# A change to a kernel

A Trainium2 kernel in Tile for eight cores. Each change is traced through the code before it is run; then its result is given, and at the end why.

## The inputs

From the reference program:

~~~python
kernel_name = 'mk_prb_d1_jaxref_r8_0d6f52'
_drawn_inputs = setup_float32
def setup_float32(seed: int=0):
    np.random.seed(seed)
    _w = jnp.asarray
    def _L0_attn_setup():
        import jax, jax.numpy as jnp
        import numpy as np
        DIM_IN, DIM_K, DIM_V, N_QUERY = (128, 128, 128, 8)
        def _kaiming_uniform(key, shape):
            fan_in = shape[-2] if len(shape) > 1 else shape[-1]
            gain = 1.0 / np.sqrt(3.0)
            bound = gain * np.sqrt(3.0 / fan_in)
            return jax.random.uniform(key, shape, jnp.float32, -bound, bound)
        key = jax.random.key(0)
        kx, kq, kk, kv, ko = jax.random.split(key, 5)
        x = jax.random.normal(kx, (4, 256, DIM_IN), dtype=jnp.float32)
        proj_q = _kaiming_uniform(kq, (N_QUERY, DIM_IN, DIM_K))
        proj_k = _kaiming_uniform(kk, (DIM_IN, DIM_K))
        proj_v = _kaiming_uniform(kv, (DIM_IN, DIM_V))
        proj_o = _kaiming_uniform(ko, (N_QUERY, DIM_IN, DIM_V))
        return {'x': x, 'proj_q': proj_q, 'proj_k': proj_k, 'proj_v': proj_v, 'proj_o': proj_o}
    _L0_attn_in = _L0_attn_setup()
    def _L0_ffn_setup():
        import jax, jax.numpy as jnp
        import numpy as np
        A, M, H = (4, 128, 128)
        E, N = (8, 512)
        key = jax.random.key(0)
        kx, k1, k2 = jax.random.split(key, 3)
        x = jax.random.normal(kx, (A, M, H), dtype=jnp.float32)
        w1 = jax.random.normal(k1, (E, H, N), dtype=jnp.float32) * 0.02
        w2 = jax.random.normal(k2, (E, N, H), dtype=jnp.float32) * 0.02
        return {'x': x, 'w1': w1, 'w2': w2}
    _L0_ffn_in = _L0_ffn_setup()
    _d = {'L0_attn_x': _L0_attn_in['x'], 'L0_attn_proj_q': _L0_attn_in['proj_q'], 'L0_attn_proj_k': _L0_attn_in['proj_k'], 'L0_attn_proj_v': _L0_attn_in['proj_v'], 'L0_attn_proj_o': _L0_attn_in['proj_o'], 'L0_ffn_w1': _L0_ffn_in['w1'], 'L0_ffn_w2': _L0_ffn_in['w2']}
    _x0 = _d['L0_attn_x']
    _d['L0_attn_x'] = jax.random.normal(jax.random.fold_in(jax.random.key(0), 1), (8, 1024, 128), dtype=_x0.dtype)
    del _x0
    return _d
def setup_float32(seed=0):
    import zlib
    import numpy as np
    out = dict(_drawn_inputs(seed))
    spreads = {}
    factors = {}
    for name, (base, spread) in spreads.items():
        noise = np.random.default_rng([zlib.crc32(name.encode()), seed]).standard_normal(out[name].shape)
        drawn = base * np.exp(spread * noise) if base else spread * noise
        out[name] = jnp.asarray(drawn.astype(out[name].dtype))
    for name, factor in factors.items():
        out[name] = (out[name] * factor).astype(out[name].dtype)
    return out
def setup_inputs():
    return {k: jnp.asarray(v).astype(jnp.bfloat16) for k, v in setup_float32(0).items()}
~~~

## The kernel

This version passes the check below.

~~~python
from contextlib import ExitStack
import concourse.bass as bass
from concourse import mybir
from concourse.libnrt import PhysicalAddress, get_dma_mask_from_physical, logical_to_physical_core_id
from concourse.masks import make_identity
BF = mybir.dt.bfloat16
F32 = mybir.dt.float32
ACT = mybir.ActivationFunctionType
ALU = mybir.AluOpType
ET = mybir.EngineType
CORES = ("core_a", "core_b", "hbm")
NH = 8
NB = 8
CB = 2
NC = 5
CQ = CB * 128
SHIFT = 65.0
LIMIT = 125.0 ** 2
AX = mybir.AxisListType.X
GROUP = [list(range(8))]
def input_shard_spec():
    return {
        "L0_attn_x": (CORES, None, None),
        "L0_ffn_w1": (CORES, None, None),
        "L0_ffn_w2": (CORES, None, None),
    }
def kernel(tc, ins, outs):
    nc = tc.nc
    x = ins["L0_attn_x"][0].rearrange("(p j) d -> p j d", j=NB)
    wq, wk = ins["L0_attn_proj_q"], ins["L0_attn_proj_k"]
    wv, wo = ins["L0_attn_proj_v"], ins["L0_attn_proj_o"]
    w1, w2 = ins["L0_ffn_w1"][0], ins["L0_ffn_w2"][0]
    out = outs[0][:, :, :].rearrange("r (p j) d -> p r (j d)", j=NB)
    x_last = ins["L0_attn_x"][0].rearrange("(h i j) d -> i h j d", h=2, j=NB)
    out_last = outs[0][:, :, :].rearrange("r (h i j) d -> i r h (j d)", h=2, j=NB)
    with ExitStack() as ctx:
        const = ctx.enter_context(tc.sbuf_pool(name="const", bufs=1))
        ptp = ctx.enter_context(tc.sbuf_pool(name="ptp", bufs=5))
        small = ctx.enter_context(tc.sbuf_pool(name="small", bufs=4))
        ring = ctx.enter_context(tc.psum_pool(name="ring", bufs=1))
        def ctile(shape, dt, name):
            return const.tile(shape, dt, name=name)
        xt = ctile([128, NB, 128], BF, "xt")
        xr = ctile([128, 2, 128], BF, "xr")
        xl = ctile([128, 2, 128], BF, "xl")
        wk_t = ctile([128, 128], BF, "wk_t")
        wv_t = ctile([128, 128], BF, "wv_t")
        wo_t = ctile([128, 4, 2, 128], BF, "wo_t")
        wq_t = ctile([128, NH, 128], BF, "wq_t")
        w1_t = ctile([128, 512], BF, "w1_t")
        w2_t = ctile([128, 4, 128], BF, "w2_t")
        wor = wo[:, :, :].rearrange("(a two) d v -> a (two d) v", two=2).rearrange("a (p e) v -> p a e v", e=2)
        wqr = wq[:, :, :].rearrange("h d k -> d h k")
        nc.sync.dma_start(out=xt[:, 0:4], in_=x[:, 0:4])
        nc.scalar.dma_start(out=wv_t[:], in_=wv[:, :])
        nc.sync.dma_start(out=wo_t[:], in_=wor)
        nc.scalar.dma_start(out=xt[:, 4:8], in_=x[:, 4:8])
        nc.scalar.preload_act_table_set("natural_log_exp_and_others")
        nc.sync.dma_start(out=wk_t[:], in_=wk[:, :])
        nc.sync.dma_start(out=wq_t[:, 0:4], in_=wqr[:, 0:4])
        nc.sync.dma_start(out=wq_t[:, 4:8], in_=wqr[:, 4:8])
        for e in range(2):
            nc.gpsimd.dma_start(out=xr[64 * e:64 * e + 64], in_=x_last[:, :, 6 + e])
        nc.sync.dma_start(out=w1_t[:], in_=w1[:, :])
        nc.sync.dma_start(out=w2_t[:], in_=w2[:, :].rearrange("(c n) h -> n c h", n=128))
        warm = ctile([128, 512], BF, "warm")
        nc.vector.memset(warm[:], 0.0)
        eps_t = ctile([128, 1], F32, "eps_t")
        nc.vector.memset(eps_t[:], 1e-5)
        ident = ctile([128, 128], BF, "ident")
        make_identity(nc, ident[:])
        va = ctile([128, NB, NH, 130], BF, "va")
        nc.gpsimd.memset(va[:, :, :, 128:129], 1.0)
        ones = ctile([128, 1], BF, "ones")
        nc.vector.memset(ones[:], 1.0)
        mean_w = ctile([128, 1], BF, "mean_w")
        nc.vector.memset(mean_w[:], 1.0 / 128)
        xn = ctile([128, NB, 128], BF, "xn")
        xnT = ctile([128, NB, 128], BF, "xnT")
        xnTf = xnT[:].rearrange("p j t -> p (j t)")
        kT = ctile([128, NB, 128], BF, "kT")
        qT = ctile([128, NH, 1024], BF, "qT")
        sq = ctile([128, NH, 1024], BF, "sq")
        sqk = ctile([128, 1024], BF, "sqk")
        safe = ctile([128, 5], F32, "safe")
        good = ctile([128, 1], mybir.dt.int32, "good")
        xbar = ctile([128, 1], BF, "xbar")
        nkbar = ctile([128, 1], F32, "nkbar")
        yacc = ctile([128, NB, 128], F32, "yacc")
        yout = ctile([128, NB, 128], BF, "yout")
        every = ctile([128, 3, 8, CQ], BF, "every")
        every_last = ctile([64, 2, 8, CQ], BF, "every_last")
        woT = ctile([128, 1152], BF, "woT")
        bw = ctile([128, NH, 128], BF, "bw")
        ge = ctile([128, 128], BF, "ge")
        gall = ctile([128, 8, 128], BF, "gall")
        g_t = ctile([128, 128], BF, "g_t")
        def slot(dt=F32):
            turn[0] += 1
            tag = f"slot{turn[0] % 3}"
            return ring.tile([128, 1024], dt, name=tag, tag=tag)
        def acc_slot(dt=F32):
            turn[1] += 1
            tag = f"acc{turn[1] % 2}"
            return ring.tile([128, 512 if dt == F32 else 1024], dt, name=tag, tag=tag)
        turn = [0, 0]
        def flat(ap):
            return ap.rearrange("p a b -> p (a b)")
        cc = ctx.enter_context(tc.collective(replica_groups=GROUP, shared_outs=[gall[:], every[:], every_last[:]], sems=1 + NC))
        ctx.enter_context(tc.manual_schedule(engines={ET.PE, ET.Activation, ET.DVE, ET.SP, ET.Pool}))
        st = ctile([128, NB, 6], F32, "st")
        mv = ctile([128, NB, 2], F32, "mv")
        lnv = ctile([128, NB], F32, "lnv")
        rstd = ctile([128, NB], F32, "rstd")
        def stats(js):
            for j in js:
                nc.vector.bn_stats(st[:, j], xt[:, j])
        def aggr(js):
            for j in js:
                nc.vector.bn_aggr(mv[:, j], st[:, j])
        def deviation(js):
            sl = slice(js[0], js[-1] + 1)
            nc.scalar.activation(lnv[:, sl], mv[:, sl, 1], ACT.Ln, bias=eps_t[:])
            nc.scalar.activation(rstd[:, sl], lnv[:, sl], ACT.Exp, scale=-0.5)
        def apply(js, eng=None):
            for j in js:
                (eng or nc.vector).tensor_scalar(xn[:, j], xt[:, j], mv[:, j, 0:1], rstd[:, j:j + 1],
                                                 ALU.subtract, ALU.mult)
        def transposes(u, js, first=False):
            if first:
                xps[u] = acc_slot(BF)
            for j in js:
                i = j - 4 * u
                nc.tensor.transpose(xps[u][:, i * 128:(i + 1) * 128], xn[:, j], ident[:])
        def evac_transposes(u):
            nc.vector.tensor_copy(xnTf[:, u * 512:(u + 1) * 512], xps[u][:, 0:512])
        xps = {}
        def evac_to(eng, dst, src):
            if eng == "a":
                nc.scalar.copy(dst, src)
            else:
                nc.vector.tensor_copy(dst, src)
        def wo_transposes(u):
            ps = acc_slot(BF)
            if u == 0:
                nc.tensor.transpose(ps[:, 0:128], wv_t[:], ident[:])
            for i in range(4):
                nc.tensor.transpose(ps[:, 128 + i * 128:256 + i * 128], wo_t[:, 2 * u + i // 2, i % 2], ident[:])
            if u == 0:
                nc.scalar.copy(woT[:, 0:640], ps[:, 0:640])
            else:
                nc.scalar.copy(woT[:, 640:1152], ps[:, 128:640])
        def bw_half(u, ps):
            rhs = woT[:, 128 + u * 512:640 + u * 512].rearrange("v (a e p) -> v a p e", a=2, e=2)
            nc.tensor.matmul(ps[:, 0:512], woT[:, 0:128], rhs, start=True, stop=True)
            evac_to("v" if u else "a", flat(bw[:, 4 * u:4 * u + 4]), ps[:, 0:512])
        ps = slot()
        for i in range(7):
            nc.tensor.matmul(ps[:, 0:512], warm[:, 0:128], warm[:], start=True, stop=True)
        stats([0, 1])
        aggr([0, 1])
        deviation([0, 1])
        stats([2, 3])
        aggr([2, 3])
        deviation([2, 3])
        wo_transposes(0)
        wo_transposes(1)
        apply([1], nc.gpsimd)
        apply([0])
        kps = slot()
        nc.tensor.matmul(kps[:, 0:1], xn[:, 0], mean_w[:], start=True, stop=True)
        stats([4])
        apply([2, 3])
        nc.vector.tensor_copy(xbar[:], kps[:, 0:1])
        transposes(0, [0, 2, 3, 1], True)
        nc.tensor.matmul(kps[:, 1:2], wk_t[:], xbar[:], start=True, stop=True)
        stats([5, 6, 7])
        evac_transposes(0)
        nc.vector.tensor_scalar(nkbar[:], kps[:, 1:2], -1.0, None, ALU.mult)
        bw_half(0, slot())
        aggr([4, 5, 6, 7])
        deviation([4, 5, 6, 7])
        D = 3
        items = []
        def keys(u, ps, eng):
            nc.tensor.matmul(ps, wk_t[:], xnTf[:, u * 512:(u + 1) * 512], start=True, stop=True)
            if eng == "a":
                nc.scalar.activation(flat(kT[:, 4 * u:4 * u + 4]), ps, ACT.Identity, bias=nkbar[:])
            else:
                nc.vector.tensor_scalar(flat(kT[:, 4 * u:4 * u + 4]), ps, nkbar[:], None, ALU.add)
        def square(eng, dst, src):
            eng.tensor_tensor(dst, src, src, ALU.mult)
        def q_item(c, u, eng, sq_eng=None):
            def fill(ps):
                for i in range(4):
                    nc.tensor.matmul(ps[:, i * CQ:(i + 1) * CQ], wq_t[:, 4 * u + i],
                                     xnTf[:, c * CQ:(c + 1) * CQ] if c < 3 else
                                     flat(xl[:]),
                                     start=True, stop=True)
            def evac(ps):
                q = qT[:, 4 * u:4 * u + 4, c * CQ:(c + 1) * CQ]
                evac_to(eng, q, ps[:].rearrange("p (h q) -> p h q", h=4))
                if sq_eng:
                    square(sq_eng, sq[:, 4 * u:4 * u + 4, c * CQ:(c + 1) * CQ], q)
            items.append((fill, evac, None))
        def v_item(g, t, eng):
            def fill(ps):
                for i in range(4):
                    nc.tensor.matmul(ps[:, i * 256:(i + 1) * 256], xnT[:, 4 * t + i], flat(bw[:, 2 * g:2 * g + 2]),
                                     start=True, stop=True)
            def evac(ps):
                evac_to(eng, va[:, 4 * t:4 * t + 4, 2 * g:2 * g + 2, 0:128],
                        ps[:].rearrange("p (j h d) -> p j h d", j=4, h=2))
            items.append((fill, evac, None))
        def run(item):
            ps = slot()
            item[0](ps)
            item[1](ps)
        nm = ctile([128, 6], BF, "nm")
        nmax = ctile([128, 6], F32, "nmax")
        def norms(ps, col, blocks, at=0, start=True):
            groups = blocks if isinstance(blocks[0], list) else [blocks]
            spans = []
            for g in groups:
                for i, b in enumerate(g):
                    nc.tensor.matmul(ps[:, at + i:at + i + 1], b, ones[:], start=start, stop=True,
                                     skip_group_check=not start)
                spans.append((at, at + len(g)))
                at += len(g)
            for i, (lo, hi) in enumerate(spans):
                nc.vector.reduce_max(nm[:, col + i:col + i + 1], ps[:, lo:hi], axis=AX)
        def decide(ps, cols, at=0, start=True):
            n = len(cols)
            for i, c in enumerate(cols):
                nc.tensor.matmul(ps[:, at + i * 128:at + 128 + i * 128], nm[:, c:c + 1].to_broadcast([128, 128]),
                                 ident[:], start=start, stop=True, skip_group_check=not start)
            nc.vector.reduce_max(nmax[:, cols[0]:cols[-1] + 1],
                                 ps[:, at:at + n * 128].rearrange("p (k t) -> p k t", k=n), axis=AX)
        def verdict(k, q, key):
            nc.vector.tensor_scalar(safe[:, k:k + 1], nmax[:, q:q + 1], nmax[:, key:key + 1], LIMIT, ALU.mult, ALU.is_le)
        def q_squares(h0, h1, c):
            return [sq[:, h, q * 128:(q + 1) * 128] for h in range(h0, h1) for q in range(c * CB, (c + 1) * CB)]
        def larger_squares(c):
            cols = slice(c * CQ, (c + 1) * CQ)
            nc.vector.tensor_tensor(sq[:, 0:4, cols], sq[:, 0:4, cols], sq[:, 4:8, cols], ALU.max)
            nc.vector.tensor_tensor(sq[:, 0:2, cols], sq[:, 0:2, cols], sq[:, 2:4, cols], ALU.max)
        SPARE = CB * 129
        hooks = {}
        def bound_hooks(k, blocks, at, then):
            def last(acc):
                decide(acc, [k + 1], SPARE + 64, False)
                verdict(k, k + 1, 0)
            hooks[at] = lambda acc: norms(acc, k + 1, blocks, SPARE, False)
            hooks[then] = last
        accs = {}
        def blocks_of(c):
            return [2 * c, 2 * c + 1] if c < 3 else [c + 3]
        def s_item(h, c, s, pieces=1):
            state = {}
            blocks = blocks_of(c)
            w = 128 * len(blocks)
            kbs = range(s * 4, s * 4 + 4) if c < 3 else range(NB)
            def fill(ps):
                for i, kb in enumerate(kbs):
                    nc.tensor.matmul(ps[:, i * w:(i + 1) * w], kT[:, kb], qT[:, h, blocks[0] * 128:blocks[0] * 128 + w],
                                     start=True, stop=True)
            def evac(ps):
                state["pt"] = pt = ptp.tile([128, 1024], BF, name="pt", tag="pt")
                k = 4 if c > 1 else 3 if c else 2 if h >= 4 else s
                n = 1024 // pieces
                for i in range(pieces):
                    nc.scalar.activation(pt[:, i * n:(i + 1) * n], ps[:, i * n:(i + 1) * n], ACT.Exp, bias=-SHIFT,
                                         scale=1.0 if c > 2 or (c == 2 and h > D - 2) else safe[:, k:k + 1])
            def post():
                pt = state["pt"]
                if kbs[0] == 0:
                    accs[h, c] = slot() if (h, c) == (NH - 1, NC - 1) else acc_slot()
                acc = accs[h, c]
                for i, kb in enumerate(kbs):
                    for qb in range(len(blocks)):
                        nc.tensor.matmul(acc[:, qb * 129:(qb + 1) * 129], pt[:, i * w + qb * 128:i * w + (qb + 1) * 128],
                                         va[:, kb, h, 0:129], start=(kb == 0 and qb == 0),
                                         stop=(kb == NB - 1 and qb == len(blocks) - 1), skip_group_check=True)
                if (h, c, s) in hooks:
                    hooks[h, c, s](acc)
                if kbs[-1] == NB - 1:
                    finish(h, c)
            items.append((fill, evac, post))
        def ffn_fill(ps):
            for j in range(NB):
                nc.tensor.matmul(ps[:, j * 128:(j + 1) * 128], xnT[:, j] if j < 6 else xl[:, j - 6], g_t[:],
                                 start=True, stop=True)
        def ffn_item():
            def evac(ps):
                nc.vector.tensor_tensor(flat(yacc[:, 0:CB]), ps[:, 0:CQ], flat(yacc[:, 0:CB]), ALU.add)
                nc.vector.tensor_tensor(flat(yacc[:, CB:6]), ps[:, CQ:768], flat(xt[:, CB:6]), ALU.add)
                nc.vector.tensor_tensor(flat(yacc[:, 6:8]), ps[:, 768:1024], flat(xr[:]), ALU.add)
            items.append((ffn_fill, evac, None))
        def slow_path():
            kept = list(turn)
            turn[0] += 1
            turn[1] += 1
            ps = slot()
            ffn_fill(ps)
            nc.vector.tensor_tensor(flat(yacc[:, 0:6]), ps[:, 0:768], flat(xt[:, 0:6]), ALU.add)
            nc.vector.tensor_tensor(flat(yacc[:, 6:8]), ps[:, 768:1024], flat(xr[:]), ALU.add)
            m = ctile([128, 1], F32, "slow_m")
            r = ctile([128, 1], F32, "slow_r")
            pb = ctile([128, NB, 128], BF, "slow_p")
            pT = ctile([128, NB, 128], BF, "slow_pT")
            vh = ctile([128, NB, 130], BF, "slow_v")
            qh = ctile([128, 1024], BF, "slow_q")
            qb = ctile([128, 128], BF, "slow_qb")
            with tc.For_i(0, NH) as h:
                nc.vector.tensor_copy(vh[:, :, 0:129], va[:, :, bass.ds(h, 1), 0:129].rearrange("p k o d -> p k (o d)"))
                nc.vector.tensor_copy(qh[:], qT[:, bass.ds(h, 1), :].rearrange("p o q -> p (o q)"))
                with tc.For_i(0, NB) as b:
                    nc.vector.tensor_copy(qb[:], qh[:, bass.ds(b * 128, 128)])
                    turn[0] = kept[0] + 1
                    ps = slot()
                    for u in range(2):
                        nc.tensor.matmul(ps[:, u * 512:(u + 1) * 512], qb[:], flat(kT[:, 4 * u:4 * u + 4]),
                                         start=True, stop=True)
                    nc.vector.reduce_max(m[:], ps[:], axis=AX, negate=True)
                    nc.scalar.activation(flat(pb[:]), ps[:], ACT.Exp, bias=m[:])
                    pp = slot(BF)
                    for kb in range(NB):
                        nc.tensor.transpose(pp[:, kb * 128:(kb + 1) * 128], pb[:, kb], ident[:])
                    nc.vector.tensor_copy(flat(pT[:]), pp[:])
                    acc = acc_slot()
                    for kb in range(NB):
                        nc.tensor.matmul(acc[:, 0:129], pT[:, kb], vh[:, kb, 0:129],
                                         start=(kb == 0), stop=(kb == NB - 1))
                    nc.vector.reciprocal(r[:], acc[:, 128:129])
                    y = yacc[:, bass.ds(b, 1)].rearrange("p o d -> p (o d)")
                    nc.vector.scalar_tensor_tensor(y, acc[:, 0:128], r[:], y, ALU.mult, ALU.add)
            nc.vector.tensor_copy(yout[:, 0:2 * CB], yacc[:, 0:2 * CB])
            turn[:] = kept
            nc.gpsimd.memset(kT[:], 0.0)
            nc.gpsimd.memset(va[:, :, :, 0:128], 0.0)
        def finish(h, c):
            acc = accs.pop((h, c))
            blocks = blocks_of(c)
            n = len(blocks)
            rl = small.tile([128, CB], F32, name="rl", tag="rl")
            a = acc[:, 0:n * 129].rearrange("p (j d) -> p j d", j=n)
            nc.vector.reciprocal(rl[:, 0:n], a[:, :, 128])
            for i, b in enumerate(blocks):
                prev = xt[:, b] if c == 0 and h == 0 else yacc[:, b]
                nc.vector.scalar_tensor_tensor(yout[:, b] if h == NH - 1 else yacc[:, b],
                                               a[:, i, 0:128], rl[:, i:i + 1], prev, ALU.mult, ALU.add)
            if h == NH - 1 and c > 1:
                gather(c)
        def ffn_weights(ps):
            w1T = ctile([128, 4, 128], BF, "w1T")
            for c in range(4):
                nc.tensor.transpose(ps[:, c * 128:(c + 1) * 128], w1_t[:, c * 128:(c + 1) * 128], ident[:])
            nc.vector.tensor_copy(flat(w1T[:]), ps[:, 0:512])
            def second():
                ps = slot()
                for c in range(4):
                    nc.tensor.matmul(ps[:, 0:128], w1T[:, c], w2_t[:, c], start=(c == 0), stop=(c == 3))
                nc.vector.tensor_copy(ge[:], ps[:, 0:128])
                inc = cc.remote_dma_broadcast_einops(gall[:], ge[:], remote_sem=cc.sems[0], repeat="R p f -> S p R f")
                cc.wait_inc(cc.sems[0], inc, acquire=[gall[:]])
            def third():
                gs = ctile([128, 4, 128], F32, "gs")
                nc.gpsimd.tensor_tensor(gs[:], gall[:, 0:4], gall[:, 4:8], ALU.add)
                nc.gpsimd.tensor_tensor(gs[:, 0:2], gs[:, 0:2], gs[:, 2:4], ALU.add)
                nc.gpsimd.tensor_tensor(g_t[:], gs[:, 0], gs[:, 1], ALU.add)
            second.third = third
            return second
        def gather(c):
            cols = slice(c * CQ, (c + 1) * CQ)
            if c < 3:
                own = [(flat(yout[:, c * CB:(c + 1) * CB]), out[:, 0, cols], lambda r: every[:, c, r])]
                got, rest = every[:, c], out[:, 1:8, cols]
            else:
                last = slice(6 * 128, 8 * 128)
                got, rest = every_last[:, c - 3], out_last[:, 1:8, c - 3, last]
                own = []
                for e in range(2):
                    at = slice((6 + e) * 128, (7 + e) * 128)
                    own.append((yout[64 * e:64 * e + 64, c + 3], out_last[:, 0, c - 3, at],
                                lambda r, e=e: every_last[:, c - 3, r, e * 128:(e + 1) * 128]))
            for mine, place, _ in own:
                nc.sync.dma_start(out=place, in_=mine)
            for arm in tc.SwitchCoreId([ET.Pool, ET.SP], n=256):
                rank = arm.logical % 8
                phys = [logical_to_physical_core_id(arm.logical - rank + r, arm.node_id_4) for r in range(8)]
                root = [p for p in range(128) if physical(p, arm.node_id_4) == arm.logical - rank][0]
                masks = {}
                for r in range(1, 8):
                    p = [p for p in range(128) if physical(p, arm.node_id_4) == arm.logical - rank + r][0]
                    masks[r] = get_dma_mask_from_physical(p, root)
                if rank == 0:
                    total = sum(bin(m).count("1") for m in masks.values()) * len(own)
                    cc.wait_inc(cc.sems[1 + c], total, acquire=[got])
                    nc.sync.dma_start(out=rest, in_=got[:, 1:8])
                else:
                    pa = PhysicalAddress.from_phys(root, node_id=arm.node_id_4)
                    for mine, _, place in own:
                        cc.remote_dma(place(rank), mine, remote_sem=cc.sems[1 + c],
                                      pid=pa.pnc, routing_id=pa.rid, dma_engine_mask=masks[rank])
        def physical(p, node):
            from concourse.libnrt import physical_to_logical_core_id
            return physical_to_logical_core_id(p, node)
        def held(item):
            item()
            fill, evac, post = items.pop()
            ps = slot()
            fill(ps)
            return lambda: evac(ps), post
        keys(0, acc_slot()[:], "v")
        square(nc.gpsimd, sqk[:, 0:512], flat(kT[:, 0:4]))
        first_q, _ = held(lambda: q_item(0, 0, "a"))
        first_q()
        apply([4, 5, 6, 7])
        first_v, _ = held(lambda: v_item(0, 0, "a"))
        second_v, _ = held(lambda: v_item(1, 0, "a"))
        transposes(1, [4, 5, 6, 7], True)
        square(nc.vector, sq[:, 0:4, 0:CQ], qT[:, 0:4, 0:CQ])
        evac_transposes(1)
        first_v()
        second_v()
        s00, p00 = held(lambda: s_item(0, 0, 0))
        bps = acc_slot()
        norms(bps, 1, [[sqk[:, i * 128:(i + 1) * 128] for i in range(4)], q_squares(0, 4, 0)])
        keys(1, acc_slot()[:], "a")
        decide(bps, [1, 2], 128)
        verdict(0, 2, 1)
        third_v, _ = held(lambda: v_item(0, 1, "v"))
        s00()
        square(nc.gpsimd, sqk[:, 512:1024], flat(kT[:, 4:8]))
        s10, p10 = held(lambda: s_item(1, 0, 0))
        third_v()
        turn[1] += 1
        second = ffn_weights(acc_slot(BF))
        s10()
        s20, p20 = held(lambda: s_item(2, 0, 0))
        s20()
        turn[1] += 1
        norms(bps, 0, [sqk[:, 512 + i * 128:640 + i * 128] for i in range(4)], 64)
        p00()
        decide(bps, [0], 384)
        nc.vector.tensor_tensor(nmax[:, 0:1], nmax[:, 0:1], nmax[:, 1:2], ALU.max)
        verdict(1, 2, 0)
        s01, p01 = held(lambda: s_item(0, 0, 1))
        s01()
        p10()
        s11, p11 = held(lambda: s_item(1, 0, 1))
        s11()
        q4, _ = held(lambda: q_item(0, 1, "v", nc.gpsimd))
        q4()
        p01()
        v3, _ = held(lambda: v_item(1, 1, "a"))
        v3()
        p11()
        s21, p21 = held(lambda: s_item(2, 0, 1))
        s21()
        p20()
        items.append((None, None, p21))
        bound_hooks(2, q_squares(4, 8, 0), (2, 0, 1), (3, 0, 0))
        q_item(1, 0, "v", nc.gpsimd)
        s_item(3, 0, 0)
        v_item(2, 0, "a")
        s_item(3, 0, 1)
        v_item(2, 1, "v")
        long_from = len(items)
        s_item(4, 0, 0)
        q_item(1, 1, "v", nc.gpsimd)
        s_item(4, 0, 1)
        v_item(3, 0, "a")
        s_item(5, 0, 0)
        v_item(3, 1, "v")
        s_item(5, 0, 1)
        s_item(6, 0, 0)
        ffn_item()
        s_item(6, 0, 1)
        s_item(7, 0, 0)
        s_item(7, 0, 1)
        hooks[4, 0, 1] = lambda acc: larger_squares(1)
        bound_hooks(3, q_squares(0, 2, 1), (5, 0, 1), (6, 0, 0))
        nc.gpsimd.tensor_copy(xl[:].rearrange("p h (e i) -> p h e i", e=2),
                              xnT[:, 6:8].rearrange("p e (h i) -> p h e i", h=2))
        for h in range(NH):
            s_item(h, 1, 0)
            if h < 4:
                q_item(2 + h // 2, h % 2, "va"[h % 2], nc.gpsimd)
            s_item(h, 1, 1)
        bound_hooks(4, q_squares(0, 2, 2) + q_squares(0, 2, 3), (5, 1, 0), (6, 1, 0))
        hooks[3, 1, 0] = lambda acc: larger_squares(2)
        hooks[4, 1, 0] = lambda acc: larger_squares(3)
        more = hooks[6, 1, 0]
        def last_decision(acc):
            more(acc)
            nc.vector.tensor_reduce(safe[:, 4:5], safe[:], axis=AX, op=ALU.min)
            nc.vector.tensor_copy(good[:], safe[:, 4:5])
        hooks[6, 1, 0] = last_decision
        check_at = len(items) - 1 + D
        for h in range(NH):
            s_item(h, 2, 0)
            s_item(h, 2, 1)
        long_to = len(items)
        for c in (3, 4):
            for h in range(NH):
                s_item(h, c, 0, 2 if c == 4 and h == NH - 1 else 1)
        n = len(items)
        posted = 0
        for i in range(n + 2):
            if i < n and items[i][0]:
                fill, evac, _ = items[i]
                ps = slot()
                fill(ps)
                evac(ps)
            lag = 2 if i < long_from or i >= long_to else D
            while posted <= i - lag:
                if items[posted][2]:
                    items[posted][2]()
                posted += 1
            if i == check_at:
                ok = nc.values_load(good[0:1, 0:1], min_val=0, max_val=1)
                with tc.If(ok == 0, preferred_fallthrough_block=False):
                    slow_path()
                gather(0)
                gather(1)
            if i == 0:
                bw_half(1, slot())
            if i == 1:
                second()
            if i == 5:
                second.third()
~~~

## The check

Each version is built for the chip and then run in the instruction-level simulator with its race detector on. The run must end, and the outputs must be finite and agree with the reference within bounds. A version can fail by a data race, a semaphore race, a deadlock, NaN or inf, wrong values, a read of memory that it has not written, or a refusal by the build. The simulator fills memory that was never written with NaN and refuses most reads of bytes that still belong to an earlier tile. Tile gives a tile its slot at its first write; tiles of one tag take their slots in the order in which the code first writes them, while other ready work may be reordered; a deadlock over slots is found when the kernel is built. The race detector takes semaphore waits and drains, with what follows from them, as order. Queue order serves between TensorE's matmuls and transposes, except in the row-tile case below; on another engine it does not order a compute instruction's write after an earlier compute instruction's read, whatever the distance. It also counts as data races, when nothing orders them, two engines on one PSUM bank and 32-partition quadrant, reads included; two matmuls from different row tiles of one tiling mode into one bank and quadrant; and two Pool instructions in which different Q7 cores both read or both write the same 16 partitions, the cores being counted from each operand's start partition. A wait on an engine's compute instruction covers its earlier compute instructions. Most reads of SBUF or PSUM bytes last written under another tensor's name are refused, padding included.

## Change 1, to the kernel above

~~~diff
--- before.py
+++ after.py
@@ -82,7 +82,7 @@
         qT = ctile([128, NH, 1024], BF, "qT")
         sq = ctile([128, NH, 1024], BF, "sq")
         sqk = ctile([128, 1024], BF, "sqk")
-        safe = ctile([128, 5], F32, "safe")
+        safe = ctile([128, 6], F32, "safe")
         good = ctile([128, 1], mybir.dt.int32, "good")
         xbar = ctile([128, 1], BF, "xbar")
         nkbar = ctile([128, 1], F32, "nkbar")
@@ -216,8 +216,8 @@
             ps = slot()
             item[0](ps)
             item[1](ps)
-        nm = ctile([128, 6], BF, "nm")
-        nmax = ctile([128, 6], F32, "nmax")
+        nm = ctile([128, 7], BF, "nm")
+        nmax = ctile([128, 7], F32, "nmax")
         def norms(ps, col, blocks, at=0, start=True):
             groups = blocks if isinstance(blocks[0], list) else [blocks]
             spans = []
@@ -248,9 +248,9 @@
         hooks = {}
         def bound_hooks(k, blocks, at, then):
             def last(acc):
-                decide(acc, [k + 1], SPARE + 64, False)
-                verdict(k, k + 1, 0)
-            hooks[at] = lambda acc: norms(acc, k + 1, blocks, SPARE, False)
+                decide(acc, [k + 2], SPARE + 64, False)
+                verdict(k, k + 2, 1)
+            hooks[at] = lambda acc: norms(acc, k + 2, blocks, SPARE, False)
             hooks[then] = last
         accs = {}
         def blocks_of(c):
@@ -266,7 +266,7 @@
                                      start=True, stop=True)
             def evac(ps):
                 state["pt"] = pt = ptp.tile([128, 1024], BF, name="pt", tag="pt")
-                k = 4 if c > 1 else 3 if c else 2 if h >= 4 else s
+                k = 4 if c > 1 else 3 if c else 2 if h >= 4 else 5 if h < 2 and s == 0 else s
                 n = 1024 // pieces
                 for i in range(pieces):
                     nc.scalar.activation(pt[:, i * n:(i + 1) * n], ps[:, i * n:(i + 1) * n], ACT.Exp, bias=-SHIFT,
@@ -411,43 +411,58 @@
             ps = slot()
             fill(ps)
             return lambda: evac(ps), post
-        keys(0, acc_slot()[:], "v")
-        square(nc.gpsimd, sqk[:, 0:512], flat(kT[:, 0:4]))
-        first_q, _ = held(lambda: q_item(0, 0, "a"))
-        first_q()
-        apply([4, 5, 6, 7])
+        kp = acc_slot()
+        nc.tensor.matmul(kp[:], wk_t[:], xnTf[:, 0:512], start=True, stop=True)
+        for i in range(2):
+            half = flat(kT[:, 2 * i:2 * i + 2])
+            nc.vector.tensor_scalar(half, kp[:, i * 256:(i + 1) * 256], nkbar[:], None, ALU.add)
+            square(nc.gpsimd, sqk[:, i * 256:(i + 1) * 256], half)
+        q_item(0, 0, "a")
+        first_q = items.pop()[0]
+        ps = slot()
+        first_q(ps)
+        for i in range(2):
+            nc.scalar.copy(qT[:, 2 * i:2 * i + 2, 0:CQ], ps[:, i * 512:(i + 1) * 512].rearrange("p (h q) -> p h q", h=2))
+        apply([4, 5])
+        square(nc.vector, sq[:, 0:2, 0:CQ], qT[:, 0:2, 0:CQ])
+        square(nc.gpsimd, sq[:, 2:4, 0:CQ], qT[:, 2:4, 0:CQ])
+        apply([6, 7])
         first_v, _ = held(lambda: v_item(0, 0, "a"))
         second_v, _ = held(lambda: v_item(1, 0, "a"))
-        transposes(1, [4, 5, 6, 7], True)
-        square(nc.vector, sq[:, 0:4, 0:CQ], qT[:, 0:4, 0:CQ])
-        evac_transposes(1)
+        transposes(1, [4, 5], True)
         first_v()
         second_v()
         s00, p00 = held(lambda: s_item(0, 0, 0))
         bps = acc_slot()
-        norms(bps, 1, [[sqk[:, i * 128:(i + 1) * 128] for i in range(4)], q_squares(0, 4, 0)])
-        keys(1, acc_slot()[:], "a")
-        decide(bps, [1, 2], 128)
-        verdict(0, 2, 1)
+        norms(bps, 2, [[sqk[:, i * 128:(i + 1) * 128] for i in range(4)], q_squares(0, 2, 0)])
+        transposes(1, [6, 7])
+        evac_transposes(1)
+        decide(bps, [2, 3], 128)
+        verdict(5, 3, 2)
+        s00()
+        norms(bps, 0, q_squares(2, 4, 0), 16)
+        keys(1, acc_slot()[:], "v")
+        square(nc.gpsimd, sqk[:, 512:1024], flat(kT[:, 4:8]))
         third_v, _ = held(lambda: v_item(0, 1, "v"))
-        s00()
-        square(nc.gpsimd, sqk[:, 512:1024], flat(kT[:, 4:8]))
+        decide(bps, [0], 384)
+        verdict(0, 0, 2)
+        third_v()
         s10, p10 = held(lambda: s_item(1, 0, 0))
-        third_v()
         turn[1] += 1
         second = ffn_weights(acc_slot(BF))
         s10()
         s20, p20 = held(lambda: s_item(2, 0, 0))
         s20()
         turn[1] += 1
-        norms(bps, 0, [sqk[:, 512 + i * 128:640 + i * 128] for i in range(4)], 64)
         p00()
-        decide(bps, [0], 384)
-        nc.vector.tensor_tensor(nmax[:, 0:1], nmax[:, 0:1], nmax[:, 1:2], ALU.max)
-        verdict(1, 2, 0)
+        norms(bps, 1, [sqk[:, 512 + i * 128:640 + i * 128] for i in range(4)], 64)
+        p10()
+        decide(bps, [1], 128)
+        nc.vector.tensor_tensor(nmax[:, 1:2], nmax[:, 1:2], nmax[:, 2:3], ALU.max)
+        nc.vector.tensor_tensor(nmax[:, 0:1], nmax[:, 0:1], nmax[:, 3:4], ALU.max)
+        verdict(1, 0, 1)
         s01, p01 = held(lambda: s_item(0, 0, 1))
         s01()
-        p10()
         s11, p11 = held(lambda: s_item(1, 0, 1))
         s11()
         q4, _ = held(lambda: q_item(0, 1, "v", nc.gpsimd))
~~~

### Trace

1. The hunks in order.
- `safe` goes from 5 to 6 fp32 columns.
- `nm` and `nmax` go from 6 to 7 columns.
- `bound_hooks` uses column `k + 2` for the query bound and column 1 for the key bound.
- The `s_item` scale picks `safe` column 5 for `h < 2 and s == 0`.
- The prologue is rewritten. It splits the key and query evacuations, splits `apply` and `transposes(1, ...)`, moves `norms`, `decide` and `verdict` calls on `bps`, moves `keys(1, ...)` to VectorE, and moves `p10()` up. It touches tags `acc0`, `acc1`, `slot0..2`, and `sq`, `sqk`, `kT`, `qT`.

2. Columns of `safe`. Who writes each before the final `nc.vector.tensor_reduce(safe[:, 4:5], safe[:], axis=AX, op=ALU.min)`? `verdict(5, 3, 2)`, `verdict(0, 0, 2)` and `verdict(1, 0, 1)` are in the prologue. `bound_hooks` with k = 2, 3, 4 writes the others. All six are written, and the min covers column 5.

3. Columns of `nm` and `nmax`. The prologue uses 2 (keys 0-3), 3 (heads 0-1), 0 (heads 2-3) and 1 (keys 4-7). The hooks use k + 2 = 4, 5, 6, and the largest index 6 fits 7 columns. `norms(bps, 2, [[...], q_squares(0, 2, 0)])` has two groups, so it writes `nm` columns 2 and 3, and `decide(bps, [2, 3], 128)` reads both.
`nmax[:, cols[0]:cols[-1] + 1]` is 2:4, two values from a k = 2 view. These agree.

4. Meaning of the bounds. `verdict(5, 3, 2)` covers heads 0-1 against keys 0-3 and serves (0,0,0) and (1,0,0).
`verdict(0, 0, 2)` covers heads 2-3 against keys 0-3 and serves (2,0,0) and (3,0,0).
Later column 1 becomes the max over all keys and column 0 the max over heads 0-3, and `verdict(1, 0, 1)` serves s = 1. The hooks then use column 1, the full key bound. The values are right.

5. First reads. `s00()` reads `safe[:, 5:6]`, and `verdict(5, 3, 2)` stands before it. `s10()` reads column 5 too. `s20()` reads column 0, written by `verdict(0, 0, 2)` earlier. `q_squares(2, 4, 0)` reads `sq[:, 2:4, 0:CQ]`, written by the Pool square. No unwritten read here.

6. Split evacuations. `kp` is one bank, [128, 512] fp32. One matmul writes it, then two VectorE reads of 256 columns each follow. In the split of `kp` Pool squares only SBUF `kT`, so no Pool instruction there touches PSUM. The two Pool squares use all 128 partitions from partition 0, so each Q7 core keeps its own 16.
The query copy reads `ps[:, i * 512:(i + 1) * 512]` as 2 heads × 256 = CQ, matching `qT[:, 2 * i:2 * i + 2, 0:CQ]`.

7. Layout inside `bps`, 512 fp32 columns. Norms write 0:4 and 4:8; decide [2, 3] writes 128:384; norms 0 writes 16:20; decide [0] writes 384:512; norms 1 writes 64:68; decide [1] writes 128:256 again. Each is a single `start=True` matmul, and the Trainium skill's PSUM page says the first-matmul flag clears bits of the bank, not its data, so no sum is lost. The later write of 128:256 follows the reduce of the earlier decide, a tracked dependency.

8. The `slot` ring. From the query item call it n: q n, first_v n+1, second_v n+2, s00 n+3, third_v n+4, s10 n+5, s20 n+6. With three tags s00 needs q evacuated (done earlier), third_v needs first_v evacuated (`first_v()` earlier), s10 needs `second_v()` and s20 needs `s00()`. All of these precede in the text. This ring closes.

9. The `acc` ring, by `turn[1]`. `wo_transposes(0)` is 1 (acc1), `wo_transposes(1)` is 2 (acc0), `transposes(0, ..., True)` is 3 (acc1). New code: `kp` 4 (acc0), `transposes(1, [4, 5], True)` 5 (acc1), `bps` 6 (acc0), `keys(1, acc_slot()[:], "v")` 7 (acc1).
`transposes(1, [6, 7])` and `evac_transposes(1)` finish with tile 5 before tile 7 is written. Good.

10. Continuing: `turn[1] += 1` gives 8, `ffn_weights(acc_slot(BF))` is 9 (acc1), `turn[1] += 1` gives 10. `p00()` runs `accs[h, c] = slot() if ... else acc_slot()` because `kbs[0] == 0`; that is 11 (acc1). The two skips keep acc0 for `bps`.

11. Then `p10()`. Its item is `s_item(1, 0, 0)`, so `kbs[0] == 0` again and (1, 0) is not the last pair: `acc_slot()` gives 12, and 12 % 2 = 0, so tag acc0. With `bufs=1` that is the slot of `bps`. Its first write is the matmul into `acc[:, 0:129]` inside `p10()`.
Is `bps` finished by then? The next line is `decide(bps, [1], 128)`, whose matmul writes `bps` and whose `reduce_max` reads it. So `bps` is not finished.

12. What does that order mean? The slot of tile 6 is freed only after all of its accessors, including the decide matmul and its reduce. The p10 matmul needs the slot. Under `tc.manual_schedule(engines={ET.PE, ...})`, TensorE is listed, so its order is taken to be the written one: the p10 matmuls stand before the decide matmul. The p10 matmul waits for the release of `bps`, the release waits for the decide matmul, and that stands behind the p10 matmul on TensorE. That is a cycle.

13. Could anything break it? The decide matmul needs only `nm[:, 1:2]` from `norms(bps, 1, ..., 64)`, so a free scheduler might lift it over `p10()`. The schedule is declared manual on all five engines, so such lifting is not shown. In the previous code `p10()` came after `decide(bps, [0], 384)`, `verdict(1, 2, 0)` and `s01()`, so tile 12 followed the last access of `bps` there. The move alone creates the overlap.

14. Remaining places. `p01`, `p11` and the rest continue accumulators (0,0) on acc1 and (1,0) on acc0, as before. `p20` takes 13 (acc1) after `finish(0, 0)` in `p01`. The hooks write SPARE = 258 onward in their accumulators, unchanged. Semaphores are untouched.

15. Weighing. Bounds, columns, shapes and the three-slot ring hold. The one fault is steps 11-12: tile 12 takes acc0 while `bps` still has a later TensorE write and VectorE read. Because tiles wait for release rather than overwrite, it should appear as a slot deadlock at build time, not as a stale read or wrong value. The residual doubt is whether the decide matmul may be reordered ahead. The forecast is a deadlock.

Verdict before the run: it deadlocks (chance of passing: 5 in 100).

### Result

The version deadlocked.

~~~text
concourse.bass_interp.DeadlockException: Deadlock detected!
Tile acc0_345 (needed by I-346, InstMatmult from kernel.py::281) is waiting for a slot of tag 'acc0' (without tag= or offset=, a tile's tag is its name) of pool 'ring' (bufs=1); all of that tag's slots are held by acc0_272.
If the tiles on a line above must be live at the same time, raise bufs= for their tag or give some of them another tag.
Core 0, ins I-347, InstMatmult from kernel.py::281 deadlocked waiting for instruction I-346, InstMatmult from kernel.py::281 to start in instruction I-347
Core 0, ins I-348, InstMatmult from kernel.py::281 deadlocked waiting for instruction I-347, InstMatmult from kernel.py::281 to start in instruction I-348
Core 0, ins I-352, InstMatmult from kernel.py::281 deadlocked waiting for instruction I-350, InstMatmult from kernels/tile_own_9
~~~

## Trying a fix

Steps 11 and 12 found it: `acc0_345`, wanted by matmul I-346, is the accumulator of `p10()`, and `acc0_272` is `bps`. I-347 and I-348 queue behind I-346. The cut line names I-352, waiting for I-350. `p10()` must follow `decide(bps, [1], 128)`, the last user of `bps`.

~~~diff
--- before.py
+++ after.py
@@ -457,6 +457,6 @@
         p00()
         norms(bps, 1, [sqk[:, 512 + i * 128:640 + i * 128] for i in range(4)], 64)
+        decide(bps, [1], 128)
         p10()
-        decide(bps, [1], 128)
         nc.vector.tensor_tensor(nmax[:, 1:2], nmax[:, 1:2], nmax[:, 2:3], ALU.max)
         nc.vector.tensor_tensor(nmax[:, 0:1], nmax[:, 0:1], nmax[:, 3:4], ALU.max)
~~~

After the swap both accesses of `bps` in the last `decide` precede the first matmul of `p10()`, so `acc0` can be released, with no dependence on later TensorE work. The accumulator order stays 11 on `acc1`, 12 on `acc0`, 13 on `acc1` after `finish(0, 0)`, and the three-slot ring is untouched. No buffer grows. The remaining risk is a race or a wrong bound in the rewritten prologue that the deadlock hid; a recount of columns and slots finds none. Chance of passing: 90 in 100.

The patched version passed the check.

The pass confirms that the swap removes the cycle, and the check found no second fault behind it on these inputs; the version was not run on a chip. The patch cures the fault. It gives up the overlap of `p10()` with the last bound: its first matmul now waits for the `reduce_max` of `decide(bps, [1], 128)`. `p10()` still precedes `s01()`, as the change intended; its old place after `s01()` would also serve.

## Why change 1 failed

The deciding rule is that a tag with `bufs=1` holds one tile until that tile's last access; it comes from the message and the code, with TensorE kept in written order. The first matmul of `p10()` waited for the slot of `bps`, whose last accesses, the matmul and `reduce_max` of `decide(bps, [1], 128)`, could not run before the matmuls of `p10()` that stood ahead in the TensorE order. In the kernel before the change, `p10()` stood after `decide(bps, [0], 384)` and `s01()`, so `bps` was finished before tile 12 was first written.

On a chip. The build stops while the instructions are being ordered, so no program exists and nothing reaches a chip.

The trace in hindsight. The forecast was right, and steps 11 and 12 decided it. The doubt of step 13 is settled: the decide matmul was not lifted over `p10()`. Step 12 took it that TensorE keeps the written order, and the failing run bears that out.

To carry over. When a call that takes a new tile from a single-slot tag is moved earlier, count the tag's turns and check that no remaining access to the tag's previous tile has to wait for the new tile's first write, whether by standing behind it on the same engine kept in written order or by needing work that does.
